# A change to a kernel

A Trainium2 kernel in raw Bass. Each change is traced through the code before it is run; then its result is given, and at the end why.

## The inputs

From the reference program:

~~~python
kernel_name = 'mk_gnn_preln_d1_gnn_r32_c5feb2'
_drawn_inputs = setup_inputs
def setup_inputs(seed: int=0):
    np.random.seed(seed)
    _w = jnp.asarray
    def _rec_inputs():
        import jax
        import jax.numpy as jnp
        _gk = jax.random.key(seed)
        x = -0.000202 + 1 * jax.random.normal(jax.random.fold_in(_gk, 1), (3125, 128), jnp.float32)
        src = jax.random.randint(jax.random.fold_in(_gk, 2), (50000,), 0, 3125, jnp.int32)
        dst = jax.random.randint(jax.random.fold_in(_gk, 3), (50000,), 0, 3125, jnp.int32)
        _o = jnp.argsort(dst, stable=True)
        src = src[_o]
        dst = dst[_o]
        edge_type_16 = jax.random.randint(jax.random.fold_in(_gk, 12), (50000,), 0, 16, jnp.int32)
        node_type_8 = jax.random.randint(jax.random.fold_in(_gk, 13), (3125,), 0, 8, jnp.int32)
        return (x, src, dst, edge_type_16, node_type_8)
    x, src, dst, edge_type_16, node_type_8 = _rec_inputs()
    def _L0_gnn_setup():
        import jax, jax.numpy as jnp
        import numpy as np
        N_NODES = 50000
        N_EDGES = 20000
        D = 128
        N_RELS = 16
        N_NTYPES = 8
        key = jax.random.key(seed)
        ks = jax.random.split(key, 9)
        return {'feats': jax.random.normal(ks[0], (N_NODES, D), dtype=jnp.float32), 'W_edge': jax.random.normal(ks[1], (N_RELS, D, D), dtype=jnp.float32) / np.sqrt(D), 'b_edge': jax.random.normal(ks[2], (N_RELS, D), dtype=jnp.float32) * 0.02, 'W_node': jax.random.normal(ks[3], (N_NTYPES, D, D), dtype=jnp.float32) / np.sqrt(D), 'b_node': jax.random.normal(ks[4], (N_NTYPES, D), dtype=jnp.float32) * 0.02, 'src': jax.random.randint(ks[5], (N_EDGES,), 0, N_NODES, dtype=jnp.int32), 'dst': jax.random.randint(ks[6], (N_EDGES,), 0, N_NODES, dtype=jnp.int32), 'ntypes': jax.random.randint(ks[7], (N_NODES,), 0, N_NTYPES, dtype=jnp.int32), 'etypes': jax.random.randint(ks[8], (N_EDGES,), 0, N_RELS, dtype=jnp.int32)}
    _L0_gnn_all = _L0_gnn_setup()
    _L0_gnn_in = {k: v for k, v in _L0_gnn_all.items() if k in ('W_edge', 'b_edge', 'W_node', 'b_node')}
    del _L0_gnn_all
    return {'x': x, 'src': src, 'dst': dst, 'edge_type_16': edge_type_16, 'node_type_8': node_type_8, 'L0_gnn_W_edge': _L0_gnn_in['W_edge'], 'L0_gnn_b_edge': _L0_gnn_in['b_edge'], 'L0_gnn_W_node': _L0_gnn_in['W_node'], 'L0_gnn_b_node': _L0_gnn_in['b_node']}
def setup_inputs(seed=0):
    import zlib
    import numpy as np
    out = dict(_drawn_inputs(seed))
    spreads = {}
    factors = {'L0_gnn_b_node': 7.548}
    for name, (base, spread) in spreads.items():
        noise = np.random.default_rng([zlib.crc32(name.encode()), seed]).standard_normal(out[name].shape)
        drawn = base * np.exp(spread * noise) if base else spread * noise
        out[name] = jnp.asarray(drawn.astype(out[name].dtype))
    for name, factor in factors.items():
        out[name] = (out[name] * factor).astype(out[name].dtype)
    return out
~~~

## The kernel

This version passes the check below. Parts that the changes do not touch are left out, as marked.

~~~python
import concourse.bass as bass
from concourse import mybir
from contextlib import ExitStack
F32, F16, I32 = mybir.dt.float32, mybir.dt.float16, mybir.dt.int32
ALU = mybir.AluOpType
ACT = mybir.ActivationFunctionType
AX = mybir.AxisListType
def gnn_layer(nc, x, src, dst, etype, ntype, w_edge, b_edge, w_node, b_node, out):
    N, D = x.shape
    E = src.shape[0]
    R = w_edge.shape[0]
    K = w_node.shape[0]
    P = 128
    NB = (N + P - 1) // P
    SEG = 8
    NLAST = N - (NB - 1) * P
    NT = (E + P - 1) // P
    NTF = E // P
    ELAST = E - NTF * P
    CH = (NT + P - 1) // P
    TC = CH * P
    PAIRS = (NT + 1) // 2
    W = 24
    W0 = 14
    RING = 4 * P
    PPB = 8
    LATE = 3
    BODY = 4 * PPB
    ITERS = (PAIRS - LATE) // BODY
    assert PAIRS - LATE - ITERS * BODY == 1 and NB == 4 * ITERS + 1 and R * W <= 512
    AHEAD = 128
    H_SCALE = 4096.0
    MID = NB * P // 2
    assert MID <= 2048
    FETCH_PARTS = ((0, 9), (9, 17), (17, NB))
    PADTYPE = 64
    PER = BODY + 2
    QUADS = (NT + 3) // 4
    WQ = 44
    CB = 7
    CITERS = QUADS // (2 * CB)
    assert CITERS * 2 * CB == QUADS and 2 * QUADS == PAIRS and CB * WQ <= 512
    CN = NB * P + WQ
    RCW = NB * R * P // P
    h_table = nc.dram_tensor("h_table", (NB * P, 2 * D), F16, kind="Internal").ap()
    cnt_table = nc.dram_tensor("cnt_table", (NB, R, P), F32, kind="Internal").ap()
    rc_table = nc.dram_tensor("rc_table", (NB, R, P), F32, kind="Internal").ap()
    ctx = ExitStack()
    with ctx:
        def sb(name, shape, dt):
            return ctx.enter_context(nc.sbuf_tensor(name, shape, dt))
        def ps(name, shape, dt=F32):
            return ctx.enter_context(nc.psum_tensor(name, shape, dt))
        def sem(name):
            return ctx.enter_context(nc.semaphore(name))
        xs = sb("xs", [P, NB, D], F32)
        hh = sb("hh", [P, NB, 2 * D], F16)
        union_a = sb("union_a", [P, 2 * R * P], F32)
        hf = union_a[:, 0:NB * D].rearrange("p (b d) -> p b d", d=D)
        Sn = union_a[:, :].rearrange("p (q t n) -> p q t n", q=2, t=R)
        union_b = sb("union_b", [P, 2 * R * P], F32)
        MROWS = 3 * CH + 1
        meta_i = union_b[:, 0:MROWS * P].bitcast(I32).rearrange("p (c e) -> p c e", e=P)
        meta_f = union_b[:, MROWS * P:2 * MROWS * P].rearrange("p (c e) -> p c e", e=P)
        cnt_q = [union_b[0:R, 0:CN], union_a[0:R, 0:CN]]
        cnt = cnt_q[0]
        rc_w = union_a[:, CN:CN + RCW]
        rcb = union_b[:, :].rearrange("p (q t n) -> p q t n", q=2, t=R)
# ... lines 69 to 85 left out
        ring_i = sb("ring_i", [1, TC // 2], I32)
        quad_i = sb("quad_i", [1, QUADS], I32)
# ... lines 88 to 100 left out
        S = sb("S", [P, R, RING + W], F32)
        G = sb("G", [P, 2 * (BODY + LATE), 2 * D], F16)
        src_s = sb("src_s", [P, 2 * BODY], I32)
        seg_s = sb("seg_s", [P, 2 * BODY], F32)
# ... lines 105 to 130 left out
        acc = [ps(f"acc{q}", [P, 512]) for q in range(4)]
# ... lines 132 to 147 left out
        meta_cast = sem("meta_cast")
        cnt_zeroed = sem("cnt_zeroed")
        cnt_ready = sem("cnt_ready")
        cnt_moved = sem("cnt_moved")
        ind_ready = sem("ind_ready")
        meta_tr = sem("meta_tr")
        dst_out = sem("dst_out")
        base_bc = sem("base_bc")
        h_ready = sem("h_ready")
        h_stored = sem("h_stored")
        src_ready = sem("src_ready")
        seg_ready = sem("seg_ready")
        viol_ready = sem("viol_ready")
        viol_sum = sem("viol_sum")
        flag_ready = sem("flag_ready")
        zeroed_s = sem("zeroed_s")
        mask_ready = sem("mask_ready")
        cvec = sem("cvec")
        c_oh = sem("c_oh")
        c_mm = sem("c_mm")
        c_out = sem("c_out")
        rc_ready = sem("rc_ready")
        rc_stored = sem("rc_stored")
        issuing = sem("issuing")
        gathered = [sem(f"gathered{u}") for u in range(BODY)]
        gathered_p = [sem(f"gathered_p{u}") for u in range(LATE)]
        staged = sem("staged")
        oh_ready = sem("oh_ready")
        pair_mm = sem("pair_mm")
        s_add = sem("s_add")
        rc_in = [sem("rc_in0"), sem("rc_in1")]
        scaled = sem("scaled")
        zeroed = sem("zeroed")
        dg_ready = sem("dg_ready")
        node_mm = sem("node_mm")
        hn_ready = sem("hn_ready")
        out_mm = sem("out_mm")
        fin = sem("fin")
        os_free = sem("os_free")
        row_in = [sem("row_in0"), sem("row_in1")]
# ... lines 188 to 197 left out
        g_mm = sem("g_mm")
        g_blk = sem("g_blk")
        g_rc = sem("g_rc")
        g_rcst = sem("g_rcst")
        FLAG_MAX = 1 << 20
        def sp_load_rc(sp, b, p):
            sp.wait_ge(scaled, b + 1)
            sp.dma_start(rcb[:, p, :, :].rearrange("p t n -> p (t n)"),
                         rc_table[bass.ds(b, 1)].rearrange("o t n -> o (t n)").to_broadcast([P, R * P])
                         ).then_inc(rc_in[p], 16)
        def sp_load_row(sp, b, p):
            sp.wait_ge(row_used, b + 1)
            tile = 2 * (LATE + PPB * b + PPB - 1) + 1
            sp.dma_start(src_row[:, p, :],
                         src[bass.ds(tile * P, P)].rearrange("(o e) -> o e", o=1).to_broadcast([P, P])
                         ).then_inc(row_in[p], 16)
        def dve_fetch(dve, b, p, use, part):
            if part == 0:
                dve.wait_ge(row_in[p], (use + 1) * 16)
                nc.vector.tensor_scalar(src_r16[:, p, :], src_row[:, p, :], float(-MID), None,
                                        ALU.add).then_inc(row_used, 1)
                dve.wait_ge(fetch_mm, b + 1)
                dve.wait_ge(row_used, b + 3)
            first, end = FETCH_PARTS[part]
            nc.vector.tensor_tensor(fetch[:, first:end, :],
                                    src_r16[:, p:p + 1, :].to_broadcast([P, end - first, P]),
                                    node_of[:, first:end, :], ALU.is_equal).then_inc(fetch_oh, 1)
        def pe_fetch(pe, b, part):
            pe.wait_ge(fetch_oh, 3 * b + part + 1)
            if part == 0:
                pe.wait_ge(fetched, b + 1)
            for k in range(*FETCH_PARTS[part]):
                last = nc.tensor.matmul(misc[:, 0:2 * D], fetch[:, k, :], hh[:, k, :],
                                        start=(k == 0), stop=(k == NB - 1))
            if part == 2:
                last.then_inc(fetch_mm, 1)
        def act_fetch(act, b, g):
            act.wait_ge(fetch_mm, b + 2)
            nc.scalar.activation(G[:, 2 * (PPB * g + PPB - 1) + 1, :], misc[:, 0:2 * D],
                                 ACT.Copy).then_inc(fetched, 1)
        def sp_store(sp, b, p, use, rows=P):
            sp.wait_ge(fin, b + 3)
            sp.dma_start(out[bass.ds(b * P, rows), :], os_[0:rows, p, :]).then_inc(stored[p], 16)
            sp.wait_ge(stored[p], (use + 1) * 16)
            sp.sem_inc(os_free, 1)
        def act_node(act, b, p):
            act.wait_ge(node_mm, b + 1)
            for k in range(K):
                last = nc.scalar.activation(dg[:, p, k, :], id16[:, :], ACT.Copy,
                                            scale=wmask[:, bass.ds(b, 1), k])
            last.then_inc(dg_ready, 1)
        def act_node_out(act, b, p):
            act.wait_ge(node_mm, b + 3)
            act.wait_ge(out_mm, b + 1)
            nc.scalar.activation(bs[0:40, p, :], bsel[0:40, bass.ds(b * P, P)], ACT.Copy)
            nc.scalar.activation(hN[:, p, :, :], node_ps[:, :, :], ACT.Copy,
                                 scale=1.0 / H_SCALE).then_inc(hn_ready, 1)
        def act_zero(act, b, r):
            act.wait_ge(scaled, b + 3)
            nc.scalar.activation(S[:, :, r * P:(r + 1) * P], zeros3, ACT.Copy).then_inc(zeroed, 1)
        def pe_node(pe, b, p):
            pe.wait_ge(dg_ready, b + 1)
            pe.wait_ge(hn_ready, b + 1)
            for half in range(2):
                kk = slice(half * K // 2, (half + 1) * K // 2)
                for part in range(2):
                    last = nc.tensor.matmul(node_ps[:, kk, :],
                                            hh[:, bass.ds(b, 1), part * D:(part + 1) * D].rearrange("p o d -> p (o d)"),
                                            dg[:, p, kk, :], start=(part == 0), stop=(part == 1))
            last.then_inc(node_mm, 1)
        def pe_out_node(pe, b, p, into=None, rows=P):
            into = out_ps if into is None else into
            pe.wait_ge(hn_ready, b + 2)
            if into is out_ps:
                pe.wait_ge(fin, b + 2)
            for k in range(K):
                nc.tensor.matmul(into[0:rows, 0:D], hN[:, p, k, 0:rows], w_all[:, R + k, :],
                                 start=(k == 0), stop=False)
            nc.tensor.matmul(into[0:rows, 0:D], bs[0:40, p, 0:rows], bias[0:40, :], start=False, stop=False)
        def pe_out_edge(pe, b, p, half, into=None, rows=P):
            into = out_ps if into is None else into
            if half == 0:
                pe.wait_ge(scaled, b + 3)
            for t in range(half * R // 2, (half + 1) * R // 2):
                last = nc.tensor.matmul(into[0:rows, 0:D], Sn[:, p, t, 0:rows], w_all[:, t, :],
                                        start=False, stop=(t == R - 1))
            if half == 1:
                last.then_inc(out_mm, 1)
        def pe_out(pe, b, p):
            pe_out_node(pe, b, p)
            pe_out_edge(pe, b, p, 0)
            pe_out_edge(pe, b, p, 1)
        def dve_scale(dve, b, p, r, use, rows=P):
            dve.wait_ge(rc_in[p], (use + 1) * 16)
            dve.wait_ge(out_mm, b + 1)
            if rows == P:
                dve.wait_ge(zeroed, b + 1)
            nc.vector.tensor_tensor(Sn[:, p, :, 0:rows], S[:, :, r * P:r * P + rows], rcb[:, p, :, 0:rows],
                                    ALU.mult).then_inc(scaled, 1)
        def dve_finish(dve, b, p, result=None, rows=P):
            result = out_ps if result is None else result
            dve.wait_ge(out_mm, b + 3)
            dve.wait_ge(os_free, b + 1)
            nc.vector.scalar_tensor_tensor(os_[0:rows, p, :], result[0:rows, 0:D], 0.0,
                                           xs[0:rows, bass.ds(b, 1), :].rearrange("p o d -> p (o d)"),
                                           ALU.max, ALU.add).then_inc(fin, 1)
        def windows(row, c0, n, engine):
            got = []
            for v in range(0, n, 4):
                m = min(4, n - v)
                got += nc.values_load_multi_w_load_instructions(
                    row[0:1, bass.ds(c0 + v, m)], engines=[engine], min_val=0,
                    max_val=(RING - 1 if row is ring_i else N - 1),
                    skip_runtime_bounds_check_because="dst is a node; the path's test bounds it")[1]
            return got
        def gather(pool, slot, index, done):
            nc.gpsimd.indirect_dma_start(
                out=G[:, slot, :], out_offset=None, in_=h_table[:, :],
                in_offset=bass.IndirectOffsetOnAxis(ap=index, axis=0)).then_inc(done, 16)
        block = ctx.enter_context(nc.Block())
        @block.sync
        def _(sp):
            sp.wait_ge(xpad_set, 1)
            for c in range(5):
                full = min(5, NB - 1 - 5 * c)
                sp.dma_start(xs[:, 5 * c:5 * c + full, :],
                             x[5 * c * P:(5 * c + full) * P, :].rearrange("(b p) d -> p b d", p=P)
                             ).then_inc(x_in[c], 16)
            sp.dma_start(xs[0:NLAST, NB - 1, :], x[(NB - 1) * P:N, :]).then_inc(x_in[4], 16)
            for k, c in enumerate((4, 0, 1, 2, 3)):
                sp.wait_ge(h_ready, k + 1)
                sp.dma_start(h_table[5 * c * P:5 * (c + 1) * P, :].rearrange("(b p) d -> p b d", p=P),
                             hh[:, 5 * c:5 * (c + 1), :]).then_inc(h_stored, 16)
            sp.dma_start(w_all[:, 0:R, :], w_edge.rearrange("t d f -> d t f")).then_inc(w_in, 16)
            sp.dma_start(w_all[:, R:R + K, :], w_node.rearrange("t d f -> d t f")).then_inc(w_in, 16)
            sp.wait_ge(consts, 2)
            sp.dma_start(bias[0:R, :], b_edge[:, :]).then_inc(w_in, 16)
            sp.dma_start(bias[32:32 + K, :], b_node[:, :]).then_inc(w_in, 16)
            sp.wait_ge(flag_ready, 1)
            bad = sp.value_load(flag[0:1, 0:1], min_val=0, max_val=FLAG_MAX)
            with sp.If(bad < 1):
                sp.wait_ge(cnt_ready, 1)
                sp.dma_start(cnt_table.rearrange("b t n -> t b n"),
                             cnt[:, 0:NB * P].rearrange("t (b n) -> t b n", n=P)).then_inc(cnt_moved, 16)
                sp.wait_ge(cnt_moved, 16)
                wide = "b t n -> (b t n)"
                sp.dma_start(rc_w, cnt_table.rearrange(wide).rearrange("(p c) -> p c", p=P)).then_inc(cnt_moved, 16)
                sp.wait_ge(rc_ready, 1)
                sp.dma_start(rc_table.rearrange(wide).rearrange("(p c) -> p c", p=P), rc_w).then_inc(rc_stored, 16)
                sp.wait_ge(rc_stored, 16)
                def body(i, first):
                    for g in range(4):
                        sp_load_row(sp, 4 * i + g, g % 2)
                        sp_load_rc(sp, 4 * i + g, g % 2)
                        if not (first and g < 2):
                            sp_store(sp, 4 * i + g - 2, g % 2, 2 * i + g // 2 - 1)
                body(0, True)
                with sp.Fori(1, ITERS) as i:
                    body(i, False)
                sp_load_rc(sp, NB - 1, 0)
                for b in (NB - 3, NB - 2, NB - 1):
                    sp_store(sp, b, b % 2, b // 2, NLAST if b == NB - 1 else P)
            with sp.Else():
                def one(b, p, use, rows=P):
                    sp.wait_ge(g_rc, b + 1)
                    sp.dma_start(rc_table[bass.ds(b, 1)].rearrange("o t n -> (o t) n"),
                                 grc[:, :]).then_inc(g_rcst, 16)
                    sp.wait_ge(g_rcst, (b + 1) * 16)
                    sp_load_rc(sp, b, p)
                    sp_store(sp, b, p, use, rows)
                with sp.Fori(0, (NB - 1) // 2) as i:
                    one(2 * i, 0, i)
                    one(2 * i + 1, 1, i)
# ... lines 371 to 374 left out
        def _(pool):
# ... lines 376 to 387 left out
            nc.gpsimd.iota(pair16[:, :], pattern=[[16, PAIRS]], base=0, channel_multiplier=0,
                           allow_small_or_imprecise_dtypes=True).then_inc(consts, 1)
            pool.wait_ge(consts, 5)
            nc.gpsimd.iota(kcol[32:64, :], pattern=[[0, 1]], base=0, channel_multiplier=1,
                           allow_small_or_imprecise_dtypes=True).then_inc(consts, 1)
            pool.wait_ge(consts, 6)
            nc.gpsimd.iota(node_col[:, :], pattern=[[P, NB]], base=-MID, channel_multiplier=1,
# ... lines 395 to 405 left out
            with pool.If(bad < 1):
                def may_issue():
                    pool.sem_inc(issuing, 1)
                with pool.Fori(0, ITERS) as i:
                    for u in range(BODY):
                        if u % PPB == 0:
                            pool.wait_ge(pair_mm, LATE + BODY * i + u + PPB)
                        if u % (BODY // 2) == 0:
                            pool.wait_ge(staged, 2 * i + u // (BODY // 2) + 1)
                        if u % PPB == 0:
                            may_issue()
                        for a in range(1 if u % PPB == PPB - 1 else 2):
                            gather(pool, 2 * u + a, src_s[:, 2 * u + a:2 * u + a + 1], gathered[u])
                pool.wait_ge(pair_mm, LATE + BODY * ITERS + PPB)
                j = PAIRS - 1
                for a in range(2):
# ... lines 422 to 429 left out
        PARTS = [slice(0, 15), slice(15, NB)]
        @block.scalar
        def _(act):
# ... lines 433 to 452 left out
            def relu(c):
                act.wait_ge(rstd_ready, 1 if c < 3 else 2)
                for b in range(5 * c, 5 * c + 5):
                    last = nc.scalar.activation(hf[:, b, :], xs[:, b, :], ACT.Relu, scale=rstd[:, b:b + 1],
                                                bias=nmr[:, b:b + 1])
                last.then_inc(relu_done, 1)
            def high(c):
                act.wait_ge(relu_done, c + 1)
                nc.scalar.activation(hh[:, 5 * c:5 * c + 5, 0:D], hf[:, 5 * c:5 * c + 5, :],
                                     ACT.Copy).then_inc(hi_done, 1)
            def std(part):
                act.wait_ge(var_ready, part + 1)
                nc.scalar.activation(vv[:, 2, PARTS[part]], vv[:, 0, PARTS[part]], ACT.Sqrt).then_inc(std_ready, 1)
# ... lines 466 to 470 left out
            act.wait_ge(meta_tr, 2)
            nc.scalar.activation(dst_t[:, :], acc[1][:, :], ACT.Copy).then_inc(dst_out, 1)
            relu(3)
            high(2)
            high(3)
            nc.scalar.activation(src_t[:, :], acc[0][:, 0:TC], ACT.Copy).then_inc(src_ready, 1)
            act.wait_ge(meta_tr, 4)
            nc.scalar.activation(et_t[:, :], acc[2][:, :], ACT.Copy).then_inc(et_out, 1)
            nc.scalar.activation(et16[:, :], acc[2][:, 0:4 * QUADS], ACT.Copy).then_inc(et_out, 1)
            nc.scalar.activation(nt_t[:, :], misc[:, 0:NB], ACT.Copy).then_inc(et_out, 1)
            for s in (zeroed, hn_ready, fetched):
# ... lines 482 to 484 left out
            act.wait_ge(h_ready, 5)
            nc.scalar.activation(count_of, iota_w[:, 0:WQ].unsqueeze(2).to_broadcast([P, WQ, 4 * CB]),
                                 ACT.Copy).then_inc(count_set, 1)
            for buf in cnt_q:
                nc.scalar.activation(buf, zcol[0:R, :].to_broadcast([R, CN]), ACT.Copy).then_inc(cnt_zeroed, 1)
            act.wait_ge(src_ready, 1)
            act.wait_ge(flag_ready, 1)
            bad = act.value_load(flag[0:1, 0:1], min_val=0, max_val=FLAG_MAX)
            with act.If(bad < 1):
                H = BODY // 2
                def stage(i, half):
                    c0 = 2 * LATE + 2 * BODY * i + 2 * H * half
                    nc.scalar.activation(src_s[:, 2 * H * half:2 * H * (half + 1)],
                                         src_t[:, bass.ds(c0, 2 * H)], ACT.Copy)
                    nc.scalar.activation(seg_s[:, 2 * H * half:2 * H * (half + 1)],
                                         seg[:, bass.ds(c0, 2 * H)], ACT.Copy).then_inc(staged, 1)
                act.wait_ge(seg_ready, 1)
                stage(0, 0)
                stage(0, 1)
                act.wait_ge(cnt_zeroed, 2)
                with act.Fori(0, CITERS) as i:
                    for q in range(2):
                        batch = 2 * i + q
                        at = windows(quad_i, batch * CB, CB, mybir.EngineType.Activation)
                        act.wait_ge(c_mm, batch + 2)
                        for v in range(CB):
                            last = nc.scalar.activation(cnt_q[(q + v) % 2][:, bass.ds(at[v], WQ)],
                                                        acc[2 + q][0:R, v * WQ:(v + 1) * WQ], ACT.Copy)
                        last.then_inc(c_out, 1)
                act.wait_ge(mask_ready, 1)
                act_node(act, 0, 0)
                nc.scalar.activation(node_of, node_col[:, :].unsqueeze(2).to_broadcast([P, NB, P]),
                                     ACT.Copy).then_inc(count_set, 1)
                act.wait_ge(ind_ready, 1)
                def body(i, first):
                    for g in range(4):
                        b = 4 * i + g
                        act_node_out(act, b, g % 2)
                        if not (first and g == 0):
                            act_zero(act, b - 1, (g - 1) % 4)
                        act_node(act, b + 1, (g + 1) % 2)
                        act_fetch(act, b, g)
                        if g % 2 == 1:
                            act.wait_ge(pair_mm, BODY + LATE + BODY * i + (g + 1) * PPB)
                            stage(i + 1, g // 2)
                body(0, True)
                with act.Fori(1, ITERS) as i:
                    body(i, False)
                act_node_out(act, NB - 1, 0)
            with act.Else():
                act.wait_ge(mask_ready, 1)
                def sweep(b):
                    with act.Fori(0, NT) as t:
                        n = b * NT + t
                        act.wait_ge(g_mm, n + 1)
                        nc.scalar.activation(src_s[:, 0:1], src_t[:, bass.ds(t, 1)],
                                             ACT.Copy).then_inc(g_src, 1)
                def one(b, p):
                    sweep(b)
                    act_node(act, b, p)
                    act.wait_ge(g_rc, b + 1)
                    act_node_out(act, b, p)
                    act_zero(act, b, p)
                with act.Fori(0, (NB - 1) // 2) as i:
                    one(2 * i, 0)
                    one(2 * i + 1, 1)
                one(NB - 1, 0)
        @block.tensor
        def _(pe):
            pe.wait_ge(consts, 3)
            pe.wait_ge(meta_cast, 1)
            for a in range(3):
                for c in range(CH):
                    last = nc.tensor.transpose(acc[a][:, c * P:(c + 1) * P], meta_f[:, a * CH + c, :], id32[:, :])
                last.then_inc(meta_tr, 1)
            nc.tensor.transpose(misc[:, 0:P], meta_f[:, 3 * CH, :], id32[:, :]).then_inc(meta_tr, 1)
            pe.wait_ge(dst_out, 1)
            nc.tensor.matmul(acc[3][:, 0:TC // 2], ones[0:1, :], dst_t[0:1, 0:TC:2],
                             start=True, stop=True).then_inc(base_bc, 1)
            pe.wait_ge(viol_ready, 1)
            pe.wait_ge(et_out, 3)
            nc.tensor.matmul(misc[0:1, 256:257], ones[:, 0:1], nviol[:, 1:2],
                             start=True, stop=True).then_inc(viol_sum, 1)
            pe.wait_ge(h_ready, 5)
            pe.wait_ge(src_ready, 1)
            for s in (node_mm, out_mm):
                pe.sem_inc(s, 2)
            pe.sem_inc(fetch_mm, 1)
            pe.sem_inc(pair_mm, BODY)
            for s in (c_mm, g_mm):
                pe.sem_inc(s, 1)
            pe.wait_ge(flag_ready, 1)
            bad = pe.value_load(flag[0:1, 0:1], min_val=0, max_val=FLAG_MAX)
            with pe.If(bad < 1):
                with pe.Fori(0, CITERS) as i:
                    for q in range(2):
                        pe.wait_ge(c_oh, 2 * i + q + 1)
                        pe.wait_ge(c_out, 2 * i + q + 1)
                        for v in range(CB):
                            for a in range(4):
                                last = nc.tensor.matmul(acc[2 + q][0:R, v * WQ:(v + 1) * WQ],
                                                        tcnt[:, q, :, 4 * v + a], ncnt[:, q, :, 4 * v + a],
                                                        start=(a == 0), stop=(a == 3))
                        last.then_inc(c_mm, 1)
                pe.wait_ge(w_in, 64)
                def sums(pair, bank, g_slot, o, got, got_value, added):
                    pe.wait_ge(got, got_value)
                    pe.wait_ge(oh_ready, pair + 1)
                    if not (isinstance(added, int) and added == 0):
                        pe.wait_ge(s_add, added)
                    window = acc[bank][:, 0:R * W].rearrange("p (t n) -> p t n", n=W)
                    for a, w in ((1, W), (0, W0)):
                        for part in range(2):
                            last = nc.tensor.matmul(window[:, :, 0:w],
                                                    G[:, 2 * g_slot + a, part * D:(part + 1) * D],
                                                    oh[:, o, a, 0:R * w].rearrange("p (t n) -> p t n", n=w),
                                                    start=(a == 1 and part == 0), stop=(a == 0 and part == 1))
                    last.then_inc(pair_mm, 1)
                for j in range(LATE):
                    if j == 2:
                        pe.wait_ge(c_out, 2 * CITERS + 1)
                    sums(j, j, BODY + j, (j - LATE) % 4, gathered_p[j], 32, 0)
                pe_node(pe, 0, 0)
                def body(i, first):
                    for u in range(BODY):
                        if u % PPB == PPB - 1:
                            pe.wait_ge(fetched, 4 * i + u // PPB + 2)
                        added = u if first else LATE + i * PER + (u - 3 if u >= 4 else u - 5)
                        sums(i * BODY + LATE + u, (u + LATE) % 4, u, u % 4, gathered[u],
                             16 * i + 16 if u % PPB == PPB - 1 else 32 * i + 32, added)
                        g, v = u // PPB, u % PPB
                        before = not (first and g == 0)
                        if v == 1 and before:
                            pe_out_node(pe, 4 * i + g - 1, (g - 1) % 2)
                        if v == 3 and before:
                            pe_out_edge(pe, 4 * i + g - 1, (g - 1) % 2, 0)
                        if v == 5 and before:
                            pe_out_edge(pe, 4 * i + g - 1, (g - 1) % 2, 1)
                        if v in (3, 4, 5):
                            pe_fetch(pe, 4 * i + g, v - 3)
                        if v == 6:
                            pe_node(pe, 4 * i + g + 1, (g + 1) % 2)
                body(0, True)
                with pe.Fori(1, ITERS) as i:
                    body(i, False)
                sums(PAIRS - 1, (PAIRS - 1) % 4, 0, 0, gathered[0], 32 * ITERS + 32,
                     LATE + (ITERS - 1) * PER + BODY - 3)
                pe_out_node(pe, NB - 2, 1)
                pe_out_node(pe, NB - 1, 0, misc, NLAST)
                for b, p, into, rows in ((NB - 2, 1, out_ps, P), (NB - 1, 0, misc, NLAST)):
                    for half in range(2):
                        pe_out_edge(pe, b, p, half, into, rows)
            with pe.Else():
                pe.wait_ge(w_in, 64)
                def tile(s, n, first, last_tile):
                    pe.wait_ge(g_rows[s // SEG], (n - s * NT + 1) * 16)
                    pe.wait_ge(g_oh, n + 1)
                    for q in range(4):
                        for part in range(2):
                            nc.tensor.matmul(acc[q][:, :], G[:, 0, part * D:(part + 1) * D],
                                             goh[:, q * 512:(q + 1) * 512],
                                             start=first and part == 0, stop=last_tile and part == 1)
                    nc.tensor.matmul(misc[0:R, 0:P], gt[:, :], gn[:, :],
                                     start=first, stop=last_tile).then_inc(g_mm, 1)
                def one(s, b, p):
                    pe.wait_ge(g_blk, b + 1)
                    tile(s, b * NT, True, False)
                    with pe.Fori(1, NT - 1) as t:
                        tile(s, b * NT + t, False, False)
                    tile(s, b * NT + NT - 1, False, True)
                    pe_node(pe, b, p)
                    pe_out(pe, b, p)
# ... lines 657 to 662 left out
        def _(dve):
            steps = [0]
            def own(ins):
                ins.then_inc(vstep, 1)
                steps[0] += 1
            def settle():
                dve.wait_ge(vstep, steps[0])
            nc.vector.memset(xs[:, NB - 1, :], 0.0)
            nc.vector.memset(vv[:, 1, :], 1.0)
            for row, value in ((CH - 1, 0), (2 * CH - 1, N - 1), (3 * CH - 1, PADTYPE), (3 * CH, PADTYPE)):
                last = nc.vector.memset(meta_i[:, row, :], value)
            last.then_inc(xpad_set, 1)
            own(nc.vector.memset(nt_row[32:64, N:NB * P], PADTYPE))
            def chunk(c):
                dve.wait_ge(x_in[c], 32 if c == 4 else 16)
                for b in range(5 * c, 5 * c + 5):
                    own(nc.vector.bn_stats(stats[:, b, :], xs[:, b, :]))
                settle()
                for b in range(5 * c, 5 * c + 5):
                    own(nc.vector.bn_aggr(mv[:, b, :], stats[:, b, :]))
            def variance(part):
                settle()
                nc.vector.tensor_scalar(vv[:, 0, PARTS[part]], mv[:, PARTS[part], 1], 1e-5, None,
                                        ALU.add).then_inc(var_ready, 1)
            def inverse(part):
                bb = PARTS[part]
# ... lines 689 to 701 left out
            def split(c):
                bb = slice(5 * c, 5 * c + 5)
                dve.wait_ge(relu_done, c + 1)
                if c < 2:
                    own(nc.vector.tensor_copy(hh[:, bb, 0:D], hf[:, bb, :]))
                    settle()
                else:
                    dve.wait_ge(hi_done, c - 1)
                nc.vector.tensor_tensor(hh[:, bb, D:2 * D], hf[:, bb, :], hh[:, bb, 0:D],
                                        ALU.subtract).then_inc(h_ready, 1)
# ... lines 712 to 753 left out
            def in_range(cols, values, low, high):
                own(nc.vector.tensor_scalar(viol[:, cols], values, -0.5 * (low + high), 2.0 / (high - low + 1),
                                            ALU.add, ALU.mult))
            in_range(slice(0, V1 // 2), rel[:, 0:V1:2], 0, W0 - 1)
            in_range(slice(V1 // 2, V1), rel[:, 1:V1:2], 0, W - 1)
            in_range(slice(V1, V2), relq[:, :], 0, WQ - 1)
            in_range(slice(V2, V3), viol[:, V2:V3], -16 * LATE, AHEAD)
            in_range(slice(V3, V4), viol[:, V3:V4], WQ, 2 * N)
            settle()
            own(nc.vector.tensor_reduce(nviol[:, 0:1], viol[:, 0:V4], AX.X, ALU.max, apply_absolute_value=True))
            settle()
            nc.vector.tensor_scalar(nviol[:, 1:2], nviol[:, 0:1], 1.0, None, ALU.is_gt).then_inc(viol_ready, 1)
            dve.wait_ge(viol_sum, 1)
            nc.vector.tensor_copy(flag[:, :], misc[0:1, 256:257]).then_inc(flag_ready, 1)
            own(nc.vector.tensor_copy(base_i[:, :], dst_t[0:1, 0:TC:2]))
            own(nc.vector.tensor_copy(quad_i[:, :], dst_t[0:1, 0:4 * QUADS:4]))
            settle()
            own(nc.vector.tensor_scalar(ring_i[:, :], base_i[:, :], RING - 1, None, ALU.bitwise_and))
            dve.wait_ge(et_out, 3)
            own(nc.vector.scalar_tensor_tensor(seg[:, 0:TC:2], et_t[:, 0:TC:2], float(W0), rel[:, 0:TC:2],
                                               ALU.mult, ALU.add))
            settle()
            nc.vector.scalar_tensor_tensor(seg[:, 1:TC:2], et_t[:, 1:TC:2], float(W), rel[:, 1:TC:2],
                                           ALU.mult, ALU.add).then_inc(seg_ready, 1)
            own(nc.vector.tensor_tensor(wmask[:, :, :], nt_t[:, :].unsqueeze(2).to_broadcast([P, NB, K]),
                                        iota_w[:, 0:K].unsqueeze(1).to_broadcast([P, NB, K]), ALU.is_equal))
            dve.wait_ge(ntrow_in, 16)
            dve.wait_ge(zeroed_s, 2)
            own(nc.vector.tensor_scalar(bsel[32:32 + K, :], nt_row[32:32 + K, :], kcol[32:32 + K, :], None,
                                        ALU.is_equal))
            settle()
            dve.sem_inc(mask_ready, 1)
            for s in (scaled, fin, os_free, row_used):
                dve.sem_inc(s, 2)
            for s in (c_out, g_blk):
                dve.sem_inc(s, 1)
            dve.wait_ge(flag_ready, 1)
            bad = dve.value_load(flag[0:1, 0:1], min_val=0, max_val=FLAG_MAX)
            def rc_of(rc, ind, count, steps_before, done):
                nc.vector.tensor_scalar(ind, count, 1.0, None, ALU.min).then_inc(cvec, 1)
                nc.vector.tensor_scalar(rc, count, 1.0, H_SCALE, ALU.max, ALU.mult).then_inc(cvec, 1)
                dve.wait_ge(cvec, steps_before + 2)
                nc.vector.reciprocal(rc, rc).then_inc(done, 1)
            with dve.If(bad < 1):
                DVE = mybir.EngineType.DVE
                def count_oh(batch, q):
                    c0 = batch * 4 * CB
                    for one_hots, column, n in ((tcnt, et16, R), (ncnt, relq, WQ)):
                        last = nc.vector.tensor_tensor(
                            one_hots[:, q, :, :],
                            column[:, bass.ds(c0, 4 * CB)].unsqueeze(1).to_broadcast([P, n, 4 * CB]),
                            count_of[:, 0:n, :], ALU.is_equal)
                    last.then_inc(c_oh, 1)
                dve.wait_ge(count_set, 1)
                count_oh(0, 0)
                count_oh(1, 1)
                with dve.Fori(1, CITERS) as i:
                    for q in range(2):
                        dve.wait_ge(c_mm, 2 * i + q)
                        count_oh(2 * i + q, q)
                def onehot(o, cols):
                    for a, width in ((0, R * W0), (1, R * W)):
                        last = nc.vector.tensor_scalar(oh[:, o, a, 0:width], iota_w[:, 0:width], cols[:, a:a + 1],
                                                       None, ALU.is_equal)
                    last.then_inc(oh_ready, 1)
                def add(pair, bank, at, adds):
                    dve.wait_ge(pair_mm, BODY + pair + 1)
                    dve.wait_ge(s_add, adds)
                    span = S[:, :, bass.ds(at, W)]
                    nc.vector.tensor_tensor(span, span,
                                            acc[bank][:, 0:R * W].rearrange("p (t n) -> p t n", n=W),
                                            ALU.add).then_inc(s_add, 1)
                dve.wait_ge(seg_ready, 1)
                dve.wait_ge(c_mm, 2 * CITERS + 1)
                onehot(1, seg[:, 0:2])
                onehot(2, seg[:, 2:4])
                onehot(3, seg[:, 4:6])
                dve.wait_ge(c_out, 2 * CITERS + 1)
                dve.wait_ge(cnt_zeroed, 2)
                nc.vector.tensor_tensor(cnt[:, 0:NB * P], cnt[:, 0:NB * P], cnt_q[1][:, 0:NB * P],
                                        ALU.add).then_inc(cnt_ready, 1)
                dve.wait_ge(cnt_ready, 1)
                nc.vector.tensor_scalar(bsel[0:R, :], cnt[:, 0:NB * P], 1.0, None, ALU.min).then_inc(ind_ready, 1)
                at = windows(ring_i, 0, LATE, DVE)
                dve.wait_ge(staged, 1)
                for j in range(LATE):
                    onehot(j, seg_s[:, 2 * j:2 * j + 2])
                    add(j, j, at[j], j)
                dve.wait_ge(count_set, 2)
                dve.wait_ge(cnt_moved, 32)
                nc.vector.tensor_scalar(rc_w, rc_w, 1.0, H_SCALE, ALU.max, ALU.mult).then_inc(cvec, 1)
                dve.wait_ge(cvec, 1)
                nc.vector.reciprocal(rc_w, rc_w).then_inc(rc_ready, 1)
                def body(i, first):
                    n0 = LATE + i * PER
                    done = 0
                    for u in range(BODY):
                        pair = LATE + i * BODY + u
                        g, v = u // PPB, u % PPB
                        if u % 4 == 0:
                            at = windows(ring_i, LATE + i * BODY + u, 4, DVE)
                        if u == BODY // 2 - 3:
                            dve.wait_ge(staged, 2 * i + 2)
                        if u == BODY - 3:
                            dve.wait_ge(staged, 2 * i + 3)
                        w = (u + 3) % BODY
                        onehot(w % 4, seg_s[:, 2 * w:2 * w + 2])
                        if v < 3:
                            dve_fetch(dve, 4 * i + g, g % 2, 2 * i + g // 2, v)
                        add(pair, (u + LATE) % 4, at[u % 4], n0 + done)
                        done += 1
                        if u == BODY - 1:
                            dve.wait_ge(zeroed, 4 * i + g + 1)
                            dve.wait_ge(s_add, n0 + done)
                            nc.vector.tensor_tensor(S[:, :, 0:W], S[:, :, 0:W], S[:, :, RING:RING + W],
                                                    ALU.add).then_inc(s_add, 1)
                            done += 1
                            dve.wait_ge(s_add, n0 + done)
                            nc.vector.memset(S[:, :, RING:RING + W], 0.0).then_inc(s_add, 1)
                            done += 1
                        if v == PPB - 1:
                            dve.wait_ge(s_add, n0 + done)
                            dve_scale(dve, 4 * i + g, g % 2, g, 2 * i + g // 2)
                        if v == 6 and not (first and g == 0):
                            dve_finish(dve, 4 * i + g - 1, (g - 1) % 2)
                    assert done == PER
# ... lines 880 to 883 left out
                add(PAIRS - 1, (PAIRS - 1) % 4, at[0], LATE + ITERS * PER)
                dve.wait_ge(s_add, LATE + ITERS * PER + 1)
                dve_scale(dve, NB - 1, 0, 0, (NB - 1) // 2, NLAST)
                dve_finish(dve, NB - 2, 1)
                dve_finish(dve, NB - 1, 0, misc, NLAST)
            with dve.Else():
                nc.vector.memset(bbase[:, 0:1], 0.0).then_inc(g_vec, 1)
                GV = 6
                def tile(b, t):
                    n = b * NT + t
                    v0 = 1 + b + n * GV
                    def done(k):
                        dve.wait_ge(g_vec, v0 + k)
# ... lines 897 to 904 left out
                    nc.vector.scalar_tensor_tensor(col, et_t[:, bass.ds(t, 1)], float(P), v,
                                                   ALU.mult, ALU.add).then_inc(g_vec, 1)
                    done(4)
                    nc.vector.scalar_tensor_tensor(d, col, 1.0, lo, ALU.add, ALU.mult).then_inc(g_vec, 1)
                    done(5)
                    nc.vector.tensor_tensor(d, d, hi, ALU.mult).then_inc(g_vec, 1)
# ... lines 911 to 915 left out
                def one(b, p, use):
# ... lines 917 to 926 left out
                    nc.vector.tensor_scalar(bbase[:, 0:1], bbase[:, 0:1], float(P), None,
                                            ALU.add).then_inc(g_vec, 1)
                    dve.sem_inc(g_blk, 1)
                    dve_scale(dve, b, p, p, use)
# ... lines 931 to 935 left out
_INS = ['x', 'src', 'dst', 'edge_type_16', 'node_type_8', 'L0_gnn_W_edge', 'L0_gnn_b_edge', 'L0_gnn_W_node',
        'L0_gnn_b_node']
def kernel(**inputs):
# ... lines 939 to 944 left out
    for name in _INS:
        a = _np.ascontiguousarray(inputs[name])
        arrays[f"in_{name}_dram"] = a
        args.append(nc.dram_tensor(f"in_{name}_dram", a.shape, _mybir.dt.from_np(a.dtype), kind="ExternalInput").ap())
    n, d = inputs['x'].shape
    args.append(nc.dram_tensor("out_0_dram", (n, d), _mybir.dt.float32, kind="ExternalOutput").ap())
# ... lines 951 to 954 left out
~~~

## The check

Each version is built for the chip and then run in the instruction-level simulator with its race detector on. The run must end, and the outputs must be finite and agree with the reference within bounds. A version can fail by a data race, a semaphore race, a deadlock, NaN or inf, wrong values, a read of memory that it has not written, or a refusal by the build. The simulator fills memory that was never written with NaN and refuses most reads of bytes that still belong to an earlier tile. The race detector takes semaphore waits and drains, with what follows from them, as order. Queue order serves between TensorE's matmuls and transposes, except in the row-tile case below; on another engine it does not order a compute instruction's write after an earlier compute instruction's read, whatever the distance. It also counts as data races, when nothing orders them, two engines on one PSUM bank and 32-partition quadrant, reads included; two matmuls from different row tiles of one tiling mode into one bank and quadrant; and two Pool instructions in which different Q7 cores both read or both write the same 16 partitions, the cores being counted from each operand's start partition. A wait on an engine's compute instruction covers its earlier compute instructions. Most reads of SBUF or PSUM bytes last written under another tensor's name are refused, padding included.

## Change 1, to the kernel above

~~~diff
--- before.py
+++ after.py
@@ -38,6 +38,7 @@
     QUADS = (NT + 3) // 4
     WQ = 44
     CB = 7
+    CA = 5
     CITERS = QUADS // (2 * CB)
     assert CITERS * 2 * CB == QUADS and 2 * QUADS == PAIRS and CB * WQ <= 512
     CN = NB * P + WQ
@@ -166,6 +167,7 @@
         c_oh = sem("c_oh")
         c_mm = sem("c_mm")
         c_out = sem("c_out")
+        c_out_v = sem("c_out_v")
         rc_ready = sem("rc_ready")
         rc_stored = sem("rc_stored")
         issuing = sem("issuing")
@@ -336,6 +338,8 @@
             sp.wait_ge(flag_ready, 1)
             bad = sp.value_load(flag[0:1, 0:1], min_val=0, max_val=FLAG_MAX)
             with sp.If(bad < 1):
+                sp_load_row(sp, 0, 0)
+                sp_load_row(sp, 1, 1)
                 sp.wait_ge(cnt_ready, 1)
                 sp.dma_start(cnt_table.rearrange("b t n -> t b n"),
                              cnt[:, 0:NB * P].rearrange("t (b n) -> t b n", n=P)).then_inc(cnt_moved, 16)
@@ -347,7 +351,8 @@
                 sp.wait_ge(rc_stored, 16)
                 def body(i, first):
                     for g in range(4):
-                        sp_load_row(sp, 4 * i + g, g % 2)
+                        if not (first and g < 2):
+                            sp_load_row(sp, 4 * i + g, g % 2)
                         sp_load_rc(sp, 4 * i + g, g % 2)
                         if not (first and g < 2):
                             sp_store(sp, 4 * i + g - 2, g % 2, 2 * i + g // 2 - 1)
@@ -505,9 +510,9 @@
                 with act.Fori(0, CITERS) as i:
                     for q in range(2):
                         batch = 2 * i + q
-                        at = windows(quad_i, batch * CB, CB, mybir.EngineType.Activation)
+                        at = windows(quad_i, batch * CB, CA, mybir.EngineType.Activation)
                         act.wait_ge(c_mm, batch + 2)
-                        for v in range(CB):
+                        for v in range(CA):
                             last = nc.scalar.activation(cnt_q[(q + v) % 2][:, bass.ds(at[v], WQ)],
                                                         acc[2 + q][0:R, v * WQ:(v + 1) * WQ], ACT.Copy)
                         last.then_inc(c_out, 1)
@@ -576,16 +581,22 @@
             pe.wait_ge(flag_ready, 1)
             bad = pe.value_load(flag[0:1, 0:1], min_val=0, max_val=FLAG_MAX)
             with pe.If(bad < 1):
-                with pe.Fori(0, CITERS) as i:
+                def count(i, first):
                     for q in range(2):
                         pe.wait_ge(c_oh, 2 * i + q + 1)
-                        pe.wait_ge(c_out, 2 * i + q + 1)
+                        if not first:
+                            pe.wait_ge(c_out, 2 * i + q)
+                            pe.wait_ge(c_out_v, 2 * i + q)
                         for v in range(CB):
                             for a in range(4):
-                                last = nc.tensor.matmul(acc[2 + q][0:R, v * WQ:(v + 1) * WQ],
+                                bank = acc[2 + q] if v < CA else acc[q]
+                                last = nc.tensor.matmul(bank[0:R, v * WQ:(v + 1) * WQ],
                                                         tcnt[:, q, :, 4 * v + a], ncnt[:, q, :, 4 * v + a],
                                                         start=(a == 0), stop=(a == 3))
                         last.then_inc(c_mm, 1)
+                count(0, True)
+                with pe.Fori(1, CITERS) as i:
+                    count(i, False)
                 pe.wait_ge(w_in, 64)
                 def sums(pair, bank, g_slot, o, got, got_value, added):
                     pe.wait_ge(got, got_value)
@@ -600,6 +611,7 @@
                                                     oh[:, o, a, 0:R * w].rearrange("p (t n) -> p t n", n=w),
                                                     start=(a == 1 and part == 0), stop=(a == 0 and part == 1))
                     last.then_inc(pair_mm, 1)
+                pe.wait_ge(c_out_v, 2 * CITERS + 1)
                 for j in range(LATE):
                     if j == 2:
                         pe.wait_ge(c_out, 2 * CITERS + 1)
@@ -785,7 +797,7 @@
             dve.sem_inc(mask_ready, 1)
             for s in (scaled, fin, os_free, row_used):
                 dve.sem_inc(s, 2)
-            for s in (c_out, g_blk):
+            for s in (c_out, c_out_v, g_blk):
                 dve.sem_inc(s, 1)
             dve.wait_ge(flag_ready, 1)
             bad = dve.value_load(flag[0:1, 0:1], min_val=0, max_val=FLAG_MAX)
@@ -804,13 +816,26 @@
                             column[:, bass.ds(c0, 4 * CB)].unsqueeze(1).to_broadcast([P, n, 4 * CB]),
                             count_of[:, 0:n, :], ALU.is_equal)
                     last.then_inc(c_oh, 1)
+                def count_out(q, at):
+                    for v in range(CA, CB):
+                        last = nc.vector.tensor_copy(cnt_q[(q + v) % 2][:, bass.ds(at[v - CA], WQ)],
+                                                     acc[q][0:R, v * WQ:(v + 1) * WQ])
+                    last.then_inc(c_out_v, 1)
                 dve.wait_ge(count_set, 1)
+                dve.wait_ge(cnt_zeroed, 2)
                 count_oh(0, 0)
                 count_oh(1, 1)
                 with dve.Fori(1, CITERS) as i:
                     for q in range(2):
+                        at = windows(quad_i, (2 * i + q - 2) * CB + CA, CB - CA, DVE)
                         dve.wait_ge(c_mm, 2 * i + q)
                         count_oh(2 * i + q, q)
+                        count_out(q, at)
+                for q in range(2):
+                    batch = 2 * CITERS - 2 + q
+                    at = windows(quad_i, batch * CB + CA, CB - CA, DVE)
+                    dve.wait_ge(c_mm, batch + 2)
+                    count_out(q, at)
                 def onehot(o, cols):
                     for a, width in ((0, R * W0), (1, R * W)):
                         last = nc.vector.tensor_scalar(oh[:, o, a, 0:width], iota_w[:, 0:width], cols[:, a:a + 1],
@@ -828,17 +853,18 @@
                 onehot(1, seg[:, 0:2])
                 onehot(2, seg[:, 2:4])
                 onehot(3, seg[:, 4:6])
+                at = windows(ring_i, 0, LATE, DVE)
+                dve.wait_ge(staged, 1)
+                for j in range(LATE):
+                    onehot(j, seg_s[:, 2 * j:2 * j + 2])
+                    add(j, j, at[j], j)
                 dve.wait_ge(c_out, 2 * CITERS + 1)
+                dve.wait_ge(c_out_v, 2 * CITERS + 1)
                 dve.wait_ge(cnt_zeroed, 2)
                 nc.vector.tensor_tensor(cnt[:, 0:NB * P], cnt[:, 0:NB * P], cnt_q[1][:, 0:NB * P],
                                         ALU.add).then_inc(cnt_ready, 1)
                 dve.wait_ge(cnt_ready, 1)
                 nc.vector.tensor_scalar(bsel[0:R, :], cnt[:, 0:NB * P], 1.0, None, ALU.min).then_inc(ind_ready, 1)
-                at = windows(ring_i, 0, LATE, DVE)
-                dve.wait_ge(staged, 1)
-                for j in range(LATE):
-                    onehot(j, seg_s[:, 2 * j:2 * j + 2])
-                    add(j, j, at[j], j)
                 dve.wait_ge(count_set, 2)
                 dve.wait_ge(cnt_moved, 32)
                 nc.vector.tensor_scalar(rc_w, rc_w, 1.0, H_SCALE, ALU.max, ALU.mult).then_inc(cvec, 1)
~~~

### Trace

1. Hunks in order.
 - `CA = 5` and semaphore `c_out_v` are new.
 - SP: row loads 0 and 1 (`src_row`, `row_used`, `row_in`) move ahead of the `cnt_ready` wait, and the body skips them.
 - ACT: evacuates windows v = 0..4 of each batch instead of 0..6.
 - PE: the first trip is peeled without `c_out` waits. Later trips wait `c_out` and `c_out_v` at `2 * i + q`. Windows v = 5, 6 go to `acc[q]`. A wait `c_out_v >= 2 * CITERS + 1` precedes the LATE sums.
 - DVE: `c_out_v` is seeded with 1. `count_out` copies v = 5, 6, with an early `cnt_zeroed` wait. The LATE onehot/add loop moves ahead of the count merge, which also waits on `c_out_v`.

2. Sizes. N = 3125 and NB = 25. NT = 391, QUADS = 98, PAIRS = 196, CITERS = 7, so there are 14 batches, n = 0..13. ITERS = 6. CN = 3244.

3. SP hunk. `sp_load_row(0)` waits `row_used >= 1` and `sp_load_row(1)` waits `>= 2`. The DVE seeds it with `dve.sem_inc(s, 2)` before its If, and that seed needs nothing from the SP's branch, so no cycle forms. `row_in[0]` and `row_in[1]` each reach 16, which `dve_fetch` expects for use 0. Load 2 waits `row_used >= 3`, met by the `tensor_scalar` that reads slot 0. The definition of `src_row` is in left-out lines; whether it shares bytes with the counting buffers cannot be read here.

4. Batch 0 and 1 on PE. Could the missing `c_out >= 1` leave a hazard? Batch 0 writes `acc[2]` and `acc[0]`, batch 1 `acc[3]` and `acc[1]`. Earlier ACT readers: `src_t` from `acc[0]` is closed by PE's `src_ready` wait, `dst_t` from `acc[1]` by `dst_out`, and `et_t`/`et16` from `acc[2]` by `et_out >= 3`. The violation inputs are made by the DVE before `viol_ready`, and PE waits `flag_ready` and `c_oh >= 1`, which come later on that engine. Any DVE read of `acc[3]` for `rel` is therefore covered.

5. Could different increments meet a `c_out` wait? The DVE's seed of 1 precedes its first `c_oh` increment on the same sequencer. ACT's first `c_out` increment needs `c_mm >= 2`, which needs batch 0, which needs `c_oh >= 1`. The seed therefore always comes first. `c_out_v` is raised by the DVE alone.

6. Steady waits. PE batch n waits both at n. With the seed, n means batches 0..n-2 are evacuated, which are the last users of banks 2+q and q. For n = 2, the value 2 is the seed plus batch 0. For n = 7, it means batches 0..5. For n = 13, batches 0..11. PE may run one batch further ahead than before, but into the other parity's banks. While it writes `acc[3]`/`acc[1]`, ACT reads `acc[2]` and DVE reads `acc[0]`, so no bank is shared.

7. DVE waits. `c_mm` is seeded 1, so batch k's matmuls give k + 2. In the loop, n = 2 waits 2 (batch 0 done), overwrites `tcnt`/`ncnt` slot 0, which batch 0 has read, and evacuates batch 0 from `acc[0]`. Window start: (2 - 2) * 7 + 5 = 5, count 2. For n = 13 it waits 13 and evacuates batch 11, start 82. The tail waits 14 and 15 for batches 12 and 13, starts 89 and 96, the last index 97 = QUADS - 1. The final `c_out_v` is 1 + 14 = 15, matching `2 * CITERS + 1`. The final `c_out` is 15 too. The increment sits on a batch's last matmul and matmuls complete in order, so both banks are covered.

8. Deadlock check. PE batch 2 needs `c_oh >= 3`, `c_out >= 2`, `c_out_v >= 2`. The DVE issues `count_oh(2)` and then `count_out` of batch 0 after batch 0's matmuls alone, and ACT needs only `c_mm >= 2`. PE batch 12 needs `c_out_v >= 12`, reached when DVE handles n = 12 on `c_mm >= 12`, that is batch 10. The chain always reaches backward. The early `cnt_zeroed >= 2` is raised by ACT before its If, after `h_ready`, with no DVE counting needed.

9. Accumulation flags. Each v is a closed group of four matmuls. A start clears the bank's bits, but no other group in that bank is open. Columns are 220..307 of `acc[q]`, inside 512. The DVE copy reads fp32 PSUM at 16 partitions and writes fp32 SBUF, one PSUM input, which is legal.

10. Do ACT and DVE write the same `cnt` bytes? Quad k = 7 * batch + v goes to buffer k % 2, since (q + v) % 2 has that parity. ACT's v = 4 and DVE's v = 6 share a buffer and are two quads apart. A quad holds 512 edges, about 32 nodes at 16 edges a node, so two quads apart is about 64 nodes, against a window of 44. The check `in_range(slice(V3, V4), ..., WQ, 2 * N)` matches a demand for a gap of at least 44, though the lines forming it are left out. The windows are disjoint, so these copies need no mutual order.

11. Who writes `cnt` before the copies, and who reads after? ACT zeroes both buffers, awaited by `cnt_zeroed >= 2`. The merge waits `c_out >= 15`, `c_out_v >= 15` and `cnt_zeroed`. `quad_i` is settled on the DVE long before its register loads.

12. LATE sums. Sum 0 writes `acc[0]` and sum 1 `acc[1]`: the new `c_out_v >= 15` closes DVE's reads of both. Sum 2 on `acc[2]` keeps `c_out >= 15`, which also covers `acc[3]` for pair 3.

13. The moved add loop. The adds need `pair_mm` at 33, 34, 35. The third needs ACT's `c_out` at 15, which depends only on `c_mm`. None needs `cnt_ready`. `onehot(1)` overwrites slot 1 after `add(0)` waited for sum 0, which read it, and slot 2 likewise follows sum 1. `S` initialization precedes through `zeroed_s >= 2`, and `staged >= 1` covers `seg_s`. PE's first body pair waits `oh_ready >= 4`, met by `onehot(0)`. ACT still waits `ind_ready` later, and the SP's count moves still begin at `cnt_ready`, so both are merely delayed.

14. Reuse of `union_b` as `rcb`: SP loads it after `rc_stored`, which follows `rc_ready` from a DVE instruction later than the `bsel` read. The order survives the move.

15. Weighing. One semaphore and a few DVE register loads are small additions. The riskiest new access is the DVE's read of `acc[0]`/`acc[1]` against PE's next write, closed by `pe.wait_ge(c_out_v, 2 * i + q)` and the final wait at 15. The unseen placement of `src_row` and register demand remain as residual risks. The forecast is a pass.

Verdict before the run: it passes the check (chance of passing: 85 in 100).

### Result

The version passed the check.

## Why change 1 passed

A near version failed with a data race:

~~~text
PsumBankConflict: PSUM bank conflict (core 0): DVE READ(acc2) and the earlier Activation READ(acc2) both use PSUM bank 2, partitions 0-31, and nothing orders them: the earlier instruction is Activation instruction #52 and engine DVE is only synchronized with Activation instructions through #45.
Prior Instruction I-836 : ACT Activation out=[dt.float32@union_b_set:R[Activation_tmp_834][[4096, 16], [1, 44]]] in=[dt.float32@acc2_set+88:[[512, 16], [1, 44]], 0, 1, 0] func=ActivationFunctionType.Copy 
Current Instruction I-3984 : DVE TensorCopy out=[dt.float32@union_a_set:R[DVE_tmp_3987][[4096, 16], [1, 44]]] in=[dt.float32@acc2_set+220:[[512, 16], [1, 44]]] 
~~~

From that version to this one:

~~~diff
--- before.py
+++ after.py
@@ -590,5 +590,6 @@
                         for v in range(CB):
                             for a in range(4):
-                                last = nc.tensor.matmul(acc[2 + q][0:R, v * WQ:(v + 1) * WQ],
+                                bank = acc[2 + q] if v < CA else acc[q]
+                                last = nc.tensor.matmul(bank[0:R, v * WQ:(v + 1) * WQ],
                                                         tcnt[:, q, :, 4 * v + a], ncnt[:, q, :, 4 * v + a],
                                                         start=(a == 0), stop=(a == 3))
@@ -611,8 +612,8 @@
                                                     start=(a == 1 and part == 0), stop=(a == 0 and part == 1))
                     last.then_inc(pair_mm, 1)
+                pe.wait_ge(c_out_v, 2 * CITERS + 1)
                 for j in range(LATE):
                     if j == 2:
                         pe.wait_ge(c_out, 2 * CITERS + 1)
-                        pe.wait_ge(c_out_v, 2 * CITERS + 1)
                     sums(j, j, BODY + j, (j - LATE) % 4, gathered_p[j], 32, 0)
                 pe_node(pe, 0, 0)
@@ -819,5 +820,5 @@
                     for v in range(CA, CB):
                         last = nc.vector.tensor_copy(cnt_q[(q + v) % 2][:, bass.ds(at[v - CA], WQ)],
-                                                     acc[2 + q][0:R, v * WQ:(v + 1) * WQ])
+                                                     acc[q][0:R, v * WQ:(v + 1) * WQ])
                     last.then_inc(c_out_v, 1)
                 dve.wait_ge(count_set, 1)
~~~

The easiest break is the evacuation of one batch by two engines. ACT and DVE both start when `c_mm` shows the batch is multiplied, and nothing orders one after the other. What keeps them apart is the bank: `bank = acc[2 + q] if v < CA else acc[q]` on PE, matched by DVE's `acc[q][0:R, v * WQ:(v + 1) * WQ]`. ACT therefore reads only `acc[2]` and `acc[3]` here, and DVE only `acc[0]` and `acc[1]`.

The near version kept all seven windows in `acc[2 + q]`. Its message names an ACT read at `acc2_set+88` (v = 2) and a DVE read at `acc2_set+220` (v = 5), same bank, partitions 0-31, unordered. Different columns do not help. The deciding rule, in the check, the message and the Trainium skill's PSUM page, is that two engines may not access one bank and quadrant unordered, reads included. The page measured ScalarE-read with VectorE-read raising the error on the chip; the near version itself was not run there.

Moving windows to `acc[0]`/`acc[1]` makes LATE sums 0 and 1 overwrite what DVE reads, so `pe.wait_ge(c_out_v, 2 * CITERS + 1)` stands before the loop: 1 + 14 = 15. Inside the counting loop, `pe.wait_ge(c_out_v, 2 * i + q)` guards reuse two batches later.

The trace in hindsight. The forecast was right. Step 6 decided it: ACT's reads and DVE's reads fall in different banks, and batch n's waits at n cover batches 0..n-2. Step 12 closed the handover to the LATE sums, and the numbers of steps 7 and 8 recount correctly. Step 4's DVE reads of `acc[3]`, step 3's placement of `src_row`, and step 10's gap values rest on left-out lines; step 13's initialization of `S` does too. The pass settles, for the simulator, that the early row loads and the added register loads do no harm. It shows nothing about a chip.

To carry over. When PSUM evacuation of one batch is split between ScalarE and VectorE, check that their unordered reads lie in different banks or quadrants, and that the next writer of each bank waits on the engine that now reads it.
